# A change to a kernel

A Trainium2 kernel in raw Bass. Each change is traced through the code before it is run; then its result is given, and at the end why.

## The inputs

From the reference program:

~~~python
kernel_name = 'mk_conv_seq_d1_conv_nchw512_026e51'
_drawn_inputs = setup_inputs
def setup_inputs(seed: int = 0):
    np.random.seed(seed)
    _w = jnp.asarray
    def _rec_inputs():
        import jax
        import jax.numpy as jnp
        _gk = jax.random.key(seed)
        x = -0.000125 + 0.9999 * jax.random.normal(jax.random.fold_in(_gk, 1), (16, 512, 64, 64), jnp.float32)
        return x
    x = _rec_inputs()
    def _L0_conv_setup():
        import jax, jax.numpy as jnp
        import numpy as np
        B, C, H, W = (16, 512, 64, 64)
        CQ = C // 8
        NEG_INF = -1e+30
        key = jax.random.key(seed)
        ks = jax.random.split(key, 8)
        x = jax.random.normal(ks[0], (B, C, H, W), dtype=jnp.float32)
        Wq = jax.random.normal(ks[1], (CQ, C), dtype=jnp.float32) * 0.02
        bq = jnp.zeros((CQ,), dtype=jnp.float32)
        Wk = jax.random.normal(ks[2], (CQ, C), dtype=jnp.float32) * 0.02
        bk = jnp.zeros((CQ,), dtype=jnp.float32)
        Wv = jax.random.normal(ks[3], (C, C), dtype=jnp.float32) * 0.02
        bv = jnp.zeros((C,), dtype=jnp.float32)
        gamma = jnp.array([0.5], dtype=jnp.float32)
        return {'x': x, 'Wq': Wq, 'bq': bq, 'Wk': Wk, 'bk': bk, 'Wv': Wv, 'bv': bv, 'gamma': gamma}
    _L0_conv_all = _L0_conv_setup()
    _L0_conv_in = {k: v for k, v in _L0_conv_all.items() if k in ('Wq', 'bq', 'Wk', 'bk', 'Wv', 'bv', 'gamma', )}
    del _L0_conv_all
    return {
        "x": x,
        "L0_conv_Wq": _L0_conv_in["Wq"],
        "L0_conv_bq": _L0_conv_in["bq"],
        "L0_conv_Wk": _L0_conv_in["Wk"],
        "L0_conv_bk": _L0_conv_in["bk"],
        "L0_conv_Wv": _L0_conv_in["Wv"],
        "L0_conv_bv": _L0_conv_in["bv"],
        "L0_conv_gamma": _L0_conv_in["gamma"],
    }
def setup_inputs(seed=0):
    import zlib
    import numpy as np
    out = dict(_drawn_inputs(seed))
    spreads = {'L0_conv_bq': (0.0, 0.461), 'L0_conv_bk': (0.0, 0.8), 'L0_conv_bv': (0.0, 0.1)}
    factors = {}
    for name, (base, spread) in spreads.items():
        noise = np.random.default_rng([zlib.crc32(name.encode()), seed]).standard_normal(out[name].shape)
        drawn = base * np.exp(spread * noise) if base else spread * noise
        out[name] = jnp.asarray(drawn.astype(out[name].dtype))
    for name, factor in factors.items():
        out[name] = (out[name] * factor).astype(out[name].dtype)
    return out
~~~

## The kernel

This version passes the check below. Parts that the changes do not touch are left out, as marked.

~~~python
from contextlib import ExitStack
import concourse.bass as bass
from concourse import mybir
ALU = mybir.AluOpType
ACT = mybir.ActivationFunctionType
F32 = mybir.dt.float32
F32R = mybir.dt.float32r
F16 = mybir.dt.float16
I32 = mybir.dt.int32
AX_X = mybir.AxisListType.X
RMAX = bass.bass_isa.ReduceOp.max
P = 128
NEG_INF = -1e30
P_SCALE = 2.0 ** 12
V_EXP = 14
MANT = 1 << 23
def criss_cross(nc, x, wqk_t, bqk, wv_t, wv, bv, gamma, out):
    B, C, H, W = x.shape
    CH = C // P
    CQ = wqk_t.shape[1] // 2
    HALF = H // 2
    PIX = H * W
    assert CQ == 64 and H == W == 64 and C == CH * P and bqk.shape[0] == P
    UNITS = 8
    ROWS = HALF // UNITS
    SPLITS = HALF // 2
    GROUPS = HALF // 4
    SET = 8
    SETS = HALF // SET
    APPLY = [("row", g) for g in range(SETS)] + [("col", g) for g in range(SETS)]
    TILES = SET * len(APPLY)
    COL_FROM = HALF
    QUARTER = H // 4
    EXP_AT = 5
    EARLY = 2
    ALL_SPLITS = 2 * SPLITS - EARLY // 2
    QK_SLOTS = 4
    RING = 7
    BEHIND_V = [("col", 0), ("x", 0), ("col", 1), ("x", 1), ("col", 2), ("col", 3), ("x", 2), ("col", 4), ("col", 5),
                ("x", 3), ("col", 6)] + [("col", n) for n in range(RING, HALF // 2)] + \
        [("x", 4), ("x", 5), ("x", 6)]
    STORES = [(0, 0), (1, 0), (1, 1), (1, 2), (1, 3), (0, 1), ("x", 7), (0, 2), (0, 3)] + \
        [(c, q) for c in (2, 3) for q in range(4)]
    POOL_QK = (0, 4, 8, 12)
    AHEAD = 3
    SETS_AT = (24, 28)
    TURN_LATE = 1
    EARLY_AMAX = 1
    STATS = 12
    AMAX_STEPS = UNITS + 5
    PITCH = HALF + 2
    v_dram = nc.dram_tensor("v_dram", (2, H, PITCH, 2 * C), F16, kind="Internal").ap()
    with ExitStack() as ctx:
        def sb(name, shape, dt):
            return ctx.enter_context(nc.sbuf_tensor(name, shape, dt))
        def sem(name):
            return ctx.enter_context(nc.semaphore(name))
        wv_hi = sb("wv_hi", [P, CH, C], F32R)
        wv_lo = sb("wv_lo", [P, CH, C], F32R)
        wqk_hi = sb("wqk_hi", [P, CH, P], F32R)
        wqk_lo = sb("wqk_lo", [P, CH, P], F32R)
        wqk_whole = sb("wqk_whole", [P, CH, P], F32)
        split_lo = sb("split_lo", [P, 2, 2, CH, P], F32R)
        pt = sb("pt", [P, 2, 2, SET, P], F16)
        ident = sb("ident", [P, P], F32)
        own = sb("own", [P, 64], F32)
# ... lines 67 to 76 left out
        l1_all = sb("l1_all", [P, 1], F32)
        amax_u = sb("amax_u", [P, UNITS], F32)
        amax_p = sb("amax_p", [P, 32], F32)
        amax_lanes = sb("amax_lanes", [32, P], F32)
        amax_top = sb("amax_top", [32, 1], F32)
        bound = sb("bound", [P, 1], F32)
        expo = sb("expo", [P, 1], I32)
        v_mul = sb("v_mul", [P, 1], F32)
        v_inv = sb("v_inv", [P, 1], F32)
        out_mul = sb("out_mul", [P, 1], F32)
# ... lines 87 to 90 left out
        mj_col = sb("mj_col", [P, HALF], F32)
        r_row = sb("r_row", [P, HALF], F32)
        def shared(*tensors):
            made = []
            for name, shape, dt in tensors[:-1]:
                with nc.sbuf_tensor(name, shape, dt) as t:
                    made.append(t)
            name, shape, dt = tensors[-1]
            return made + [sb(name, shape, dt)]
        pt_whole, split_hi = shared(("pt_whole", [P, 2, SET, 64], F32), ("split_hi", [P, 2, 2, CH, P], F32R))
        pt_first, queries, v_ring = shared(("pt_first", [P, 2, SET, 64], F32), ("queries", [CQ, PIX], F32),
                                           ("v_ring", [P, RING, 2, CH, 2 * P], F16))
        more_hi, s_row = shared(("more_hi", [P, 2, 2, CH, P], F32R), ("s_row", [P, HALF, 64], F32))
        more_lo, s_col = shared(("more_lo", [P, 2, 2, CH, P], F32R), ("s_col", [P, HALF, 64], F32))
        with nc.sbuf_tensor("before_weights", [P, CH * PIX - 2 * CH * C], F32), \
                nc.sbuf_tensor("wv_t_sb", [P, CH, C], F32) as wv_t_sb, \
                nc.sbuf_tensor("wv_sb", [P, CH, C], F32) as wv_sb:
            pass
        xs, v_rows, keys, q_cols = [None] * 2, [None] * 2, [None] * 2, [None] * 2
        for region in (1, 0):
            m = 1 - region
            with nc.sbuf_tensor(f"keys{m}", [CQ, PIX], F32) as keys[m], \
                    nc.sbuf_tensor(f"q_cols{m}", [CQ, HALF, P], F32) as q_cols[m]:
# ... lines 114 to 116 left out
        def v_tile(m, t):
            row = HALF * (t % 2) + t - t % 2
            return ap(v_rows[m][:, 0, row, :], [(2 * H * W, CH), (1, 2 * P)])
        ps = ctx.enter_context(nc.psum_tensor("ps", [P, 8, 512], F32))
        S_BANK, V_BANK, QK_BANK, PT_BANK = 0, 4, 6, 4
        V_BANKS, S_BANKS = 4, 4
        OUT_BANKS = (0, 1, 2, 3, 6, 7)
        OUTS = len(OUT_BANKS)
        w_loaded = sem("w_loaded")
        w_rest_loaded = sem("w_rest_loaded")
        w_split = sem("w_split")
        consts = sem("consts")
        ident_zero = sem("ident_zero")
        ident_made = sem("ident_made")
        own_step = sem("own_step")
# ... lines 132 to 134 left out
        hi_split = sem("hi_split")
        lo_split = sem("lo_split")
        lo_split_pool = sem("lo_split_pool")
        qk_mm = sem("qk_mm")
# ... lines 139 to 145 left out
        scale_step = sem("scale_step")
# ... lines 147 to 149 left out
        v_mm = sem("v_mm")
# ... lines 151 to 160 left out
        added = sem("added")
        def ap(base, dims):
            return bass.AP(base.tensor, base.offset, [base.ap[0], *[list(d) for d in dims]])
        def x_rows(m, r, n):
            return ap(xs[m][:, 0, r, :], [(HALF * W, 2 * CH), (1, n * W)])
        def x_tiles(m, j):
            return ap(xs[m][:, 0, 2 * j, :], [(W, 2), (HALF * W, 2 * CH), (1, W)])
        def rows_of(s):
            return s if s < SPLITS else s - SPLITS + EARLY // 2
        def split_for_v(t):
            return 0 if t < EARLY else SPLITS + (t - EARLY) // 2
        def slot(part, s):
            if s < SPLITS and s % QK_SLOTS >= 2:
                return {"hi": more_hi, "lo": more_lo}[part][:, s % 2]
            return {"hi": split_hi, "lo": split_lo}[part][:, rows_of(s) % 2]
        def by_row(split):
            return split.rearrange("p r c (a w) -> p r (c a) w", a=2)
        def unit_pixels(part, i):
            return part[:, ROWS * P * i:ROWS * P * (i + 1)]
        def by_parity(part, i):
            return unit_pixels(part, i).rearrange("p (r e j) -> p r e j", e=2, j=HALF)
        def col_keys(t, part):
            return ap(part[:, 2 * t:2 * t + 1], [(W, H), (1, 2)])
        def unit_pairs(t, b, m, i):
            chans = t[b].rearrange("(c p) h w -> p c h w", p=P)
            rows = [slice(a * HALF + ROWS * i, a * HALF + ROWS * (i + 1)) for a in range(2)]
            return [(chans[:, :, r, :].rearrange("p c h w -> p c (h w)"),
                     xs[m][:, :, r, :].rearrange("p c h w -> p c (h w)")) for r in rows]
        def over_line(stats):
            return stats[:].unsqueeze(2).to_broadcast([P, HALF, 64])
        def v_bank(t):
            return ps[:, V_BANK + t % V_BANKS, :].rearrange("p (c n) -> p c n", n=P)
        def pt_bank(g):
            return S_BANK + g if g < 2 else PT_BANK + g % 2
        def transposed(g, a, k):
            pairs = ps[64 * k:64 * k + 64, pt_bank(g), 64 * a:64 * a + 1]
            return ap(pairs, [(P, SET // 2), (1, HALF), (HALF, 2)] if g < SETS else [(P, SET // 2), (2, HALF), (1, 2)])
        def placed(g, part, a, k):
            pairs = pt[64 * a:64 * a + 64, g % 2, part].rearrange("p (i k) n -> p i k n", k=2)
            return pairs[:, :, k, 64 * a:64 * a + 64].rearrange("p i (j e) -> p i j e", e=2)
        def whole(g):
            return pt_first[:, g] if g < 2 else pt_whole[:, g % 2]
        def placed_whole(g, a, k):
            return whole(g)[64 * a:64 * a + 64].rearrange("p (i k) (j e) -> p i k j e", k=2, e=2)[:, :, k]
        def is_split(s):
            return s >= SPLITS or s % 2 == 0
        def by_pool(s):
            return is_split(s) and (s >= SPLITS or s in POOL_QK)
        def by_vector(s):
            return is_split(s) and not by_pool(s)
        DVE_SPLITS = sum(by_vector(s) for s in range(ALL_SPLITS))
        POOL_SPLITS = sum(by_pool(s) for s in range(ALL_SPLITS))
        HI_SPLITS = DVE_SPLITS + POOL_SPLITS
        def wait_hi_split(eng, b, s):
            eng.wait_ge(hi_split, b * HI_SPLITS + sum(is_split(r) for r in range(s + 1)))
        def wait_lo_split(eng, b, s):
            if by_pool(s):
                n = sum(by_pool(r) for r in range(s + 1))
                eng.wait_ge(lo_split_pool, b * POOL_SPLITS + n)
            else:
                n = sum(by_vector(r) for r in range(s + 1))
                eng.wait_ge(lo_split, b * DVE_SPLITS + n)
        def split_low(eng, b, m, s):
            wait_hi_split(eng, b, s)
            if s < SPLITS:
                eng.wait_ge(x_loaded[s // 2], b * 32 + 32)
            slot_free(eng, b, s)
            eng.tensor_tensor(by_row(slot("lo", s)), x_tiles(m, rows_of(s)), by_row(slot("hi", s)).bitcast(F32),
                              ALU.subtract).then_inc(lo_split_pool if by_pool(s) else lo_split, 1)
        def slot_free(eng, b, s):
            if s < QK_SLOTS:
                return
            j = rows_of(s)
            if s == QK_SLOTS:
                eng.wait_ge(v_mm, b * HALF + EARLY)
            elif s < SPLITS:
                eng.wait_ge(qk_mm, b * SPLITS + s - QK_SLOTS + 1)
            elif j <= 2:
                eng.wait_ge(qk_mm, b * SPLITS + SPLITS - QK_SLOTS + j % 2 + 1)
            else:
                eng.wait_ge(v_mm, b * HALF + 2 * j - 2)
        block = ctx.enter_context(nc.Block())
        @block.sync
        def _(sp):
            def load(b, m, i):
                for src, dst in unit_pairs(x, b, m, i):
                    sp.dma_start(dst, src).then_inc(x_loaded[i], 16)
            sp.dma_start(wqk_whole[:], wqk_t.rearrange("(c p) n -> p c n", p=P)).then_inc(w_loaded, 16)
            sp.dma_start(bqk_sb[:], bqk).then_inc(w_loaded, 16)
            sp.dma_start(wv_t_sb[:], wv_t.rearrange("(c p) n -> p c n", p=P)).then_inc(w_loaded, 16)
            load(0, 0, 0)
            sp.dma_start(gamma_sb[:], gamma).then_inc(w_rest_loaded, 16)
            sp.dma_start(bv_sb[:], bv).then_inc(w_rest_loaded, 16)
            sp.dma_start(wv_sb[:], wv.rearrange("(c p) n -> p c n", p=P)).then_inc(w_rest_loaded, 16)
            for i in range(1, UNITS):
                load(0, 0, i)
            def column_tiles(b, n):
                if n >= RING:
                    sp.wait_ge(out_mm, b * TILES + COL_FROM + 2 * (n - RING) + 2)
                sp.dma_start(v_ring[:, n % RING].rearrange("p t c s -> p (t c s)"),
                             v_dram[:, :, 2 * n:2 * n + 2, :].rearrange("a h t c -> (a h) (t c)")
                             ).then_inc(col_loaded[n % RING], 16)
            def next_unit(b, m, i):
                sp.wait_ge(out_mm, b * TILES + ROWS * (i + 1))
                load(b + 1, 1 - m, i)
            def store(b, m, c, q):
                rows = slice(QUARTER * q, QUARTER * (q + 1))
                chans = out[b].rearrange("(c p) h w -> c p h w", p=P)
                sp.dma_start(chans[c, :, rows, :].rearrange("p h w -> p (h w)"),
                             xs[m][:, c, rows, :].rearrange("p h w -> p (h w)")).then_inc(stored[c][q], 16)
            def image(b, m, following):
                for t in range(HALF):
                    sp.wait_ge(v_hi, b * HALF + t + 1)
                    sp.wait_ge(v_lo, b * HALF + t + 1)
                    for a in range(2):
                        for side in range(2):
                            first = 64 * a + side
                            sp.dma_start(v_dram[side, 2 * t + a, 0:HALF, :].rearrange("w (c s) -> w c s", c=CH),
                                         v_tile(m, t)[first:first + W - side:2]).then_inc(v_stored, 16)
                sp.wait_ge(v_stored, b * (HALF * 64) + HALF * 64)
                sp.wait_ge(pt_lo, b * len(APPLY) + 2)
                for what, n in BEHIND_V:
                    if what == "col":
                        column_tiles(b, n)
                    elif following:
                        next_unit(b, m, n)
                sp.wait_ge(added, b * TILES + TILES)
                for what, n in STORES:
                    if what == "x" and following:
                        next_unit(b, m, n)
                    elif what != "x":
                        store(b, m, what, n)
            if B > 2:
                with sp.Fori(0, B - 2, 2) as b:
                    for m in range(2):
                        image(b + m, m, True)
            image(B - 2, 0, True)
            image(B - 1, 1, False)
            for q in range(4):
                sp.wait_ge(stored[0][q], 16 * B + 16)
            for c in range(1, CH):
                sp.wait_ge(stored[c][0], 64 * B + 16)
        @block.tensor
        def _(pe):
            pe.wait_ge(w_split, 4)
            pe.wait_ge(consts, 4)
            pe.wait_ge(ident_made, 1)
            def products(dst, chunks):
                for c, (lh, ll, rh, rl) in enumerate(chunks):
                    pe.matmul(dst, lh, rh, start=(c == 0), stop=False)
                    pe.matmul(dst, lh, rl, start=False, stop=False)
                    last = pe.matmul(dst, ll, rh, start=False, stop=(c == CH - 1))
                return last
            def split_ready(b, s):
                wait_hi_split(pe, b, s)
                wait_lo_split(pe, b, s)
            def v_tiles(b, start, end):
                for t in range(start, end):
                    hi, lo = (slot(part, split_for_v(t))[:, t % 2] for part in ("hi", "lo"))
                    if t % 2 == 0:
                        split_ready(b, split_for_v(t))
                    if t >= V_BANKS:
                        pe.wait_ge(v_lo, b * HALF + t - V_BANKS + 1)
                    elif t >= V_BANKS - 2:
                        pe.wait_ge(q_made, b * UNITS + UNITS - (V_BANKS - 1 - t))
                        pe.wait_ge(k_made, b * UNITS + UNITS - (V_BANKS - 1 - t))
                    last = products(ps[:, V_BANK + t % V_BANKS, :],
                                    [(hi[:, c], lo[:, c], wv_hi[:, c], wv_lo[:, c]) for c in range(CH)])
                    last.then_inc(v_mm, 1)
            def image(b, m):
                for s in range(SPLITS):
# ... lines 332 to 339 left out
                    else:
                        pe.wait_ge(x_loaded[s // 2], b * 32 + 32)
                        for c in range(CH):
                            chunk = ap(xs[m][:, c, 2 * s, :], [(W, 2), (HALF * W, 2), (1, W)])
                            last = pe.matmul(dst, wqk_whole[:, c], chunk, start=(c == 0), stop=(c == CH - 1))
                    last.then_inc(qk_mm, 1)
                    if s == 0:
                        v_tiles(b, 0, EARLY)
                for n in range(2 * GROUPS):
                    if n < GROUPS:
                        pe.wait_ge(q_made, b * UNITS + n + 1)
# ... lines 351 to 353 left out
                    if n >= S_BANKS:
                        pe.wait_ge(s_out, b * 2 * GROUPS + n - S_BANKS + 1)
                    for k in range(4):
                        t = 4 * (n % GROUPS) + k
# ... lines 358 to 364 left out
                def transposes(g):
                    kind, n = APPLY[g]
                    src = s_row if kind == "row" else s_col
                    if g in (2, 3):
                        pe.wait_ge(v_lo, b * HALF + HALF - V_BANKS + g % 2 + 1)
                    for k in range(SET // 2):
                        t = SET * n + 2 * k
                        last = pe.transpose(ps[:, pt_bank(g), P * k:P * k + P],
                                            src[:, t:t + 2, :].rearrange("p k u -> p (k u)"), ident[:])
                    last.then_inc(pt_mm, 1)
                v_tiles(b, EARLY, SETS_AT[0])
                pe.wait_ge(probs, b * 2 + 1)
                transposes(0)
                v_tiles(b, *SETS_AT)
# ... lines 379 to 418 left out
        def _(act):
            act.wait_ge(w_loaded, 16 * 3)
            act.activation(wqk_hi[:], wqk_whole[:], ACT.Copy).then_inc(w_split, 1)
            act.activation(wv_hi[:], wv_t_sb[:], ACT.Copy).then_inc(w_split, 1)
            def split(b, m, s):
                if s < SPLITS and s % 2 == 0:
                    act.wait_ge(x_loaded[s // 2], b * 32 + 32)
                slot_free(act, b, s)
                act.activation(by_row(slot("hi", s)), x_tiles(m, rows_of(s)), ACT.Copy).then_inc(hi_split, 1)
            def image(b, m):
                for s in range(AHEAD):
                    if is_split(s):
                        split(b, m, s)
                for i in range(UNITS):
                    for s in (2 * i + AHEAD, 2 * i + AHEAD + 1):
                        if s < SPLITS + 2 and is_split(s):
                            split(b, m, s)
                    act.wait_ge(qk_mm, b * SPLITS + 2 * i + 2)
                    act.activation(by_parity(queries, i),
                                   ap(ps[0:CQ, QK_BANK + i % 2, 0:1], [(W, 2 * ROWS), (1, 2), (2, HALF)]),
                                   ACT.Identity, bias=bqk_sb[0:CQ, :]).then_inc(q_made, 1)
                for n in range(2 * GROUPS):
                    act.wait_ge(s_mm, b * 2 * GROUPS + n + 1)
                    dst = s_row if n < GROUPS else s_col
                    half_step, step = (64, 1) if n < GROUPS else (1, 2)
                    for a in range(2):
                        src = ap(ps[64 * a:64 * a + 64, S_BANK + n % S_BANKS, half_step * a:half_step * a + 1],
                                 [(P, 4), (step, 64)])
                        t = 4 * (n % GROUPS)
                        last = act.activation(dst[64 * a:64 * a + 64, t:t + 4, :], src, ACT.Copy)
                    last.then_inc(s_out, 1)
                def probabilities_out(g):
                    act.wait_ge(pt_mm, b * len(APPLY) + g + 1)
                    if g >= 2:
                        act.wait_ge(out_mm, b * TILES + SET * (g - 1))
                        act.wait_ge(pt_lo, b * len(APPLY) + g - 1)
                    for semaphore, dst in ((pt_hi, lambda a, k: placed(g, 0, a, k)),
                                           (pt_out, lambda a, k: placed_whole(g, a, k))):
                        for k in range(2):
                            for a in range(2):
                                last = act.activation(dst(a, k), transposed(g, a, k), ACT.Copy)
                        last.then_inc(semaphore, 1)
                act.wait_ge(scale_step, b * 4 + 3)
                for c in (2, 3):
                    act.wait_ge(stored[c][0], b * 64 + 16)
                for j in range(SPLITS):
                    for t in (2 * j, 2 * j + 1):
                        act.wait_ge(v_mm, b * HALF + t + 1)
                        act.activation(v_tile(m, t)[:, :, 0:P], v_bank(t), ACT.Copy,
                                       scale=v_mul[:, 0:1]).then_inc(v_hi, 1)
                    if 1 <= j < SPLITS - 2:
                        split(b, m, split_for_v(2 * j + 4))
                    if 2 * j in SETS_AT:
                        probabilities_out(SETS_AT.index(2 * j))
                    if j % 2 == 1:
                        wait_lo_split(act, b, split_for_v(2 * j))
                        for c in range(CH):
                            place = ap(xs[m][:, c, ROWS * (j // 2), :], [(HALF * W, 2), (1, ROWS * W)])
                            last = act.activation(place, place, ACT.Identity, bias=gbv[:, c:c + 1])
                        last.then_inc(biased, 1)
                    if j in (EXP_AT, EXP_AT + 1):
                        n = j - EXP_AT
                        act.wait_ge(shifted, b * 2 + n + 1)
                        s = (s_row, s_col)[n]
                        act.activation(s[:], s[:], ACT.Exp).then_inc(exped, 1)
                for g in range(2, len(APPLY)):
                    probabilities_out(g)
                act.wait_ge(pt_lo, b * len(APPLY) + len(APPLY))
# ... lines 487 to 490 left out
        def _(dve):
            dve.memset(pt[:], 0.0).then_inc(consts, 1)
            dve.memset(amax_p[:], 0.0).then_inc(consts, 1)
            dve.memset(neg_inf[:], NEG_INF).then_inc(consts, 1)
            dve.wait_ge(w_loaded, 16 * 3)
            dve.wait_ge(w_split, 2)
            dve.tensor_tensor(wqk_lo[:], wqk_whole[:], wqk_hi[:].bitcast(F32), ALU.subtract).then_inc(w_split, 1)
            dve.tensor_tensor(wv_lo[:], wv_t_sb[:], wv_hi[:].bitcast(F32), ALU.subtract).then_inc(w_split, 1)
            dve.wait_ge(w_rest_loaded, 16 * 3)
            dve.tensor_reduce(l1[:], wv_sb[:], AX_X, ALU.add, apply_absolute_value=True).then_inc(l1_step, 1)
            dve.wait_ge(l1_step, 1)
            dve.tensor_reduce(l1p[:], l1[:], AX_X, ALU.max).then_inc(l1_step, 1)
            dve.tensor_scalar(gbv[:], bv_sb[:], gamma_sb[:, 0:1], None, ALU.mult).then_inc(consts, 1)
            dve.tensor_scalar(gsc[:], gamma_sb[:], 1.0 / P_SCALE, None, ALU.mult).then_inc(l1_step, 1)
            dve.wait_ge(l1_step, 4)
            dve.wait_ge(own_step, 4)
            dve.wait_ge(consts, 4)
            def swap(dst, src):
                for q, r in ((0, 0), (1, 2), (2, 1), (3, 3)):
                    last = dve.transpose(dst[32 * r:32 * r + 32, :], src[32 * q:32 * q + 32, :])
                return last
            def image(b, m):
                def split_next(s):
                    if s < SPLITS and by_vector(s):
                        split_low(dve, b, m, s)
                def step(n):
                    dve.wait_ge(stat, b * STATS + n)
                def amax_of_unit(i):
                    dve.wait_ge(x_loaded[i], b * 32 + 32)
                    dve.tensor_reduce(amax_u[:, i:i + 1], x_rows(m, ROWS * i, ROWS), mybir.AxisListType.XY, ALU.max,
                                      apply_absolute_value=True).then_inc(amax_step, 1)
# ... lines 522 to 544 left out
                dve.tensor_scalar(mj_row[0:32, :], amax_top[:].to_broadcast([32, 32]), 1.0, None,
                                  ALU.mult).then_inc(amax_step, 1)
                dve.wait_ge(amax_step, b * AMAX_STEPS + UNITS + 4)
                for q in range(4):
                    last = dve.transpose(mj_col[32 * q:32 * q + 32, :], mj_row[0:32, :])
                last.then_inc(amax_step, 1)
                dve.wait_ge(amax_step, b * AMAX_STEPS + UNITS + 5)
                dve.tensor_scalar(bound[:], mj_col[:, 0:1], l1_all[:, 0:1], 2.0 ** -90, ALU.mult,
                                  ALU.max).then_inc(scale_step, 1)
                dve.wait_ge(scale_step, b * 4 + 1)
                dve.tensor_scalar(expo[:], bound[:].bitcast(I32), 0x7F800000, None,
                                  ALU.bitwise_and).then_inc(scale_step, 1)
                dve.wait_ge(scale_step, b * 4 + 2)
                dve.tensor_scalar(v_inv[:].bitcast(I32), expo[:], float(-V_EXP * MANT), None, ALU.add)
                dve.tensor_scalar(v_mul[:].bitcast(I32), expo[:], -1.0, float((254 + V_EXP) * MANT), ALU.mult,
                                  ALU.add).then_inc(scale_step, 1)
                dve.wait_ge(scale_step, b * 4 + 3)
                dve.tensor_scalar(out_mul[:], v_inv[:], gsc[:, 0:1], None, ALU.mult).then_inc(scale_step, 1)
                for j in range(SPLITS):
                    for t in (2 * j, 2 * j + 1):
                        if t == 0:
                            dve.wait_ge(s_out, b * 2 * GROUPS + 2 * GROUPS)
                        dve.wait_ge(v_hi, b * HALF + t + 1)
                        dve.scalar_tensor_tensor(out=v_tile(m, t)[:, :, P:2 * P], in0=v_bank(t),
                                                 scalar=v_mul[:, 0:1], in1=v_tile(m, t)[:, :, 0:P], op0=ALU.mult,
                                                 op1=ALU.subtract).then_inc(v_lo, 1)
                    if j == 0:
                        dve.tensor_reduce(m_row[:], s_row[:], AX_X, ALU.max).then_inc(stat, 1)
                    if j == 1:
                        dve.copy_predicated(s_col[:], ap(own[:], [(0, HALF), (1, 64)]).bitcast(I32),
# ... lines 575 to 588 left out
                    if j == EXP_AT + 2:
# ... lines 590 to 600 left out
                        step(11)
                        swap(mj_col, mj_row).then_inc(stat, 1)
                        step(12)
                    if j in (EXP_AT + 3, EXP_AT + 4):
                        s, r = ((s_row, mj_row), (s_col, mj_col))[j - EXP_AT - 3]
                        dve.tensor_tensor(s[:], s[:], over_line(r), ALU.mult).then_inc(probs, 1)
                dve.wait_ge(biased, b * UNITS + UNITS)
                dve.wait_ge(scale_step, b * 4 + 4)
                for t in range(HALF):
                    dve.wait_ge(out_mm, b * TILES + t + 1)
                    place = x_rows(m, t, 1)
                    sums = ps[:, OUT_BANKS[t % OUTS], :].rearrange("p (c n) -> p c n", n=W)
                    dve.scalar_tensor_tensor(out=place, in0=sums, scalar=out_mul[:, 0:1], in1=place,
                                             op0=ALU.mult, op1=ALU.add).then_inc(added, 1)
                dve.wait_ge(added, b * TILES + COL_FROM)
                for t in range(0, HALF, 2):
# ... lines 617 to 626 left out
        def _(pool):
# ... lines 628 to 645 left out
            def wait(semaphore, value, n):
                pool.wait_ge(semaphore, value)
                pool.tensor_tensor(tick[:, n:n + 1], zero[:], zero[:], ALU.add)
            def image(b, m):
                def turn_q(i):
                    pool.wait_ge(q_made, b * UNITS + i + 1)
                    if i == 0:
                        pool.wait_ge(stored[1][0], b * 64 + 16)
                    for a in range(2):
                        src = ap(queries[:, ROWS * P * i + W * a:ROWS * P * i + W * a + 1],
                                 [(P, ROWS), (HALF, 2), (1, HALF)])
                        dst = ap(q_cols[m][:, 0, HALF * a + ROWS * i:HALF * a + ROWS * i + 1],
                                 [(1, ROWS), (64, 2), (P, HALF)])
                        last = pool.tensor_tensor(dst, src, ap(zero[0:CQ], [(0, ROWS), (0, 2), (0, HALF)]), ALU.add)
                    last.then_inc(q_turned, 1)
                def split_next(s):
                    if by_pool(s) and s < SPLITS + 2:
                        split_low(pool, b, m, s)
                for s in range(AHEAD):
                    split_next(s)
                for i in range(UNITS):
                    split_next(2 * i + AHEAD)
                    split_next(2 * i + AHEAD + 1)
                    if i >= TURN_LATE:
                        turn_q(i - TURN_LATE)
                for i in range(UNITS - TURN_LATE, UNITS):
                    turn_q(i)
                for s in range(SPLITS + 2, ALL_SPLITS):
                    split_low(pool, b, m, s)
                for g in range(len(APPLY)):
                    if g == 0:
                        pool.wait_ge(lo_split_pool, (b + 1) * POOL_SPLITS)
                    pool.wait_ge(pt_hi, b * len(APPLY) + g + 1)
                    pool.wait_ge(pt_out, b * len(APPLY) + g + 1)
                    for a in range(2):
                        half = slice(64 * a, 64 * a + 64)
                        high, low = (pt[half, g % 2, part, :, half] for part in range(2))
                        last = pool.tensor_tensor(low, whole(g)[half], high, ALU.subtract)
                    last.then_inc(pt_lo, 1)
# ... lines 685 to 687 left out
_OUT = ((16, 512, 64, 64), "float32")
def kernel(x, L0_conv_Wq, L0_conv_bq, L0_conv_Wk, L0_conv_bk, L0_conv_Wv, L0_conv_bv, L0_conv_gamma):
# ... lines 690 to 704 left out
    args = [nc.dram_tensor(name, a.shape, mybir.dt.from_np(a.dtype), kind="ExternalInput").ap()
            for name, a in arrays.items()]
    shape, dtype = _OUT
    args.append(nc.dram_tensor("out_dram", shape, mybir.dt.from_np(np.dtype(dtype)), kind="ExternalOutput").ap())
# ... lines 709 to 711 left out
~~~

## The check

Each version is built for the chip and then run in the instruction-level simulator with its race detector on. The run must end, and the outputs must be finite and agree with the reference within bounds. A version can fail by a data race, a semaphore race, a deadlock, NaN or inf, wrong values, a read of memory that it has not written, or a refusal by the build. The simulator fills memory that was never written with NaN and refuses most reads of bytes that still belong to an earlier tile.

## Change 1, to the kernel above

~~~diff
--- before.py
+++ after.py
@@ -32,8 +32,8 @@
     COL_FROM = HALF
     QUARTER = H // 4
     EXP_AT = 5
-    EARLY = 2
-    ALL_SPLITS = 2 * SPLITS - EARLY // 2
+    ALL_SPLITS = 2 * SPLITS
+    TOP = 14
     QK_SLOTS = 4
     RING = 7
     BEHIND_V = [("col", 0), ("x", 0), ("col", 1), ("x", 1), ("col", 2), ("col", 3), ("x", 2), ("col", 4), ("col", 5),
@@ -45,7 +45,9 @@
     AHEAD = 3
     SETS_AT = (24, 28)
     TURN_LATE = 1
-    EARLY_AMAX = 1
+    EARLY_AMAX = 5
+    SPLITS_AT = GROUPS + 4
+    SCALE_STEPS = 9
     STATS = 12
     AMAX_STEPS = UNITS + 5
     PITCH = HALF + 2
@@ -55,12 +57,11 @@
             return ctx.enter_context(nc.sbuf_tensor(name, shape, dt))
         def sem(name):
             return ctx.enter_context(nc.semaphore(name))
-        wv_hi = sb("wv_hi", [P, CH, C], F32R)
-        wv_lo = sb("wv_lo", [P, CH, C], F32R)
+        wv_hi = sb("wv_hi", [P, CH, C], F16)
+        wv_lo = sb("wv_lo", [P, CH, C], F16)
         wqk_hi = sb("wqk_hi", [P, CH, P], F32R)
         wqk_lo = sb("wqk_lo", [P, CH, P], F32R)
         wqk_whole = sb("wqk_whole", [P, CH, P], F32)
-        split_lo = sb("split_lo", [P, 2, 2, CH, P], F32R)
         pt = sb("pt", [P, 2, 2, SET, P], F16)
         ident = sb("ident", [P, P], F32)
         own = sb("own", [P, 64], F32)
@@ -80,6 +81,11 @@
         amax_lanes = sb("amax_lanes", [32, P], F32)
         amax_top = sb("amax_top", [32, 1], F32)
         bound = sb("bound", [P, 1], F32)
+        x_top, x_expo = sb("x_top", [P, 1], F32), sb("x_expo", [P, 1], I32)
+        x_mul, x_inv = sb("x_mul", [P, 1], F32), sb("x_inv", [P, 1], F32)
+        w_top, w_expo = sb("w_top", [P, 1], F32), sb("w_expo", [P, 1], I32)
+        w_mul, w_inv = sb("w_mul", [P, 1], F32), sb("w_inv", [P, 1], F32)
+        v_raw = sb("v_raw", [P, 1], F32)
         expo = sb("expo", [P, 1], I32)
         v_mul = sb("v_mul", [P, 1], F32)
         v_inv = sb("v_inv", [P, 1], F32)
@@ -97,9 +103,12 @@
                     made.append(t)
             name, shape, dt = tensors[-1]
             return made + [sb(name, shape, dt)]
-        pt_whole, split_hi = shared(("pt_whole", [P, 2, SET, 64], F32), ("split_hi", [P, 2, 2, CH, P], F32R))
+        half_lo, split_lo = shared(("half_lo", [P, 2, 2, CH, P], F16), ("split_lo", [P, 2, 2, CH, P], F32R))
+        pt_whole, half_hi, split_hi = shared(("pt_whole", [P, 2, SET, 64], F32), ("half_hi", [P, 2, 2, CH, P], F16),
+                                             ("split_hi", [P, 2, 2, CH, P], F32R))
         pt_first, queries, v_ring = shared(("pt_first", [P, 2, SET, 64], F32), ("queries", [CQ, PIX], F32),
                                            ("v_ring", [P, RING, 2, CH, 2 * P], F16))
+        scaled = sb("scaled", [P, 2, 2 * CH, W], F32)
         more_hi, s_row = shared(("more_hi", [P, 2, 2, CH, P], F32R), ("s_row", [P, HALF, 64], F32))
         more_lo, s_col = shared(("more_lo", [P, 2, 2, CH, P], F32R), ("s_col", [P, HALF, 64], F32))
         with nc.sbuf_tensor("before_weights", [P, CH * PIX - 2 * CH * C], F32), \
@@ -125,6 +134,9 @@
         w_loaded = sem("w_loaded")
         w_rest_loaded = sem("w_rest_loaded")
         w_split = sem("w_split")
+        wv_step = sem("wv_step")
+        x_scaled = sem("x_scaled")
+        x_times = sem("x_times")
         consts = sem("consts")
         ident_zero = sem("ident_zero")
         ident_made = sem("ident_made")
@@ -166,15 +178,19 @@
         def x_tiles(m, j):
             return ap(xs[m][:, 0, 2 * j, :], [(W, 2), (HALF * W, 2 * CH), (1, W)])
         def rows_of(s):
-            return s if s < SPLITS else s - SPLITS + EARLY // 2
+            return s % SPLITS
         def split_for_v(t):
-            return 0 if t < EARLY else SPLITS + (t - EARLY) // 2
+            return SPLITS + t // 2
         def slot(part, s):
             if s < SPLITS and s % QK_SLOTS >= 2:
                 return {"hi": more_hi, "lo": more_lo}[part][:, s % 2]
-            return {"hi": split_hi, "lo": split_lo}[part][:, rows_of(s) % 2]
+            if s >= SPLITS:
+                return {"hi": half_hi, "lo": half_lo}[part][:, s % 2]
+            return {"hi": split_hi, "lo": split_lo}[part][:, s % 2]
         def by_row(split):
             return split.rearrange("p r c (a w) -> p r (c a) w", a=2)
+        def by_line(half):
+            return half.rearrange("p c (a w) -> p (c a) w", a=2)
         def unit_pixels(part, i):
             return part[:, ROWS * P * i:ROWS * P * (i + 1)]
         def by_parity(part, i):
@@ -205,11 +221,12 @@
         def is_split(s):
             return s >= SPLITS or s % 2 == 0
         def by_pool(s):
-            return is_split(s) and (s >= SPLITS or s in POOL_QK)
+            return is_split(s) and (s in POOL_QK or s > SPLITS and s % 4)
         def by_vector(s):
             return is_split(s) and not by_pool(s)
         DVE_SPLITS = sum(by_vector(s) for s in range(ALL_SPLITS))
         POOL_SPLITS = sum(by_pool(s) for s in range(ALL_SPLITS))
+        POOL_HALVES = sum(by_pool(s) for s in range(SPLITS, ALL_SPLITS))
         HI_SPLITS = DVE_SPLITS + POOL_SPLITS
         def wait_hi_split(eng, b, s):
             eng.wait_ge(hi_split, b * HI_SPLITS + sum(is_split(r) for r in range(s + 1)))
@@ -225,18 +242,33 @@
             if s < SPLITS:
                 eng.wait_ge(x_loaded[s // 2], b * 32 + 32)
             slot_free(eng, b, s)
-            eng.tensor_tensor(by_row(slot("lo", s)), x_tiles(m, rows_of(s)), by_row(slot("hi", s)).bitcast(F32),
-                              ALU.subtract).then_inc(lo_split_pool if by_pool(s) else lo_split, 1)
+            if s < SPLITS:
+                done = eng.tensor_tensor(by_row(slot("lo", s)), x_tiles(m, s), by_row(slot("hi", s)).bitcast(F32),
+                                         ALU.subtract)
+            else:
+                hi_rows, lo_rows = (by_row(slot(part, s)) for part in ("hi", "lo"))
+                if by_pool(s):
+                    before = sum(by_pool(r) for r in range(SPLITS, s))
+                    eng.wait_ge(lo_split_pool, b * POOL_SPLITS + sum(by_pool(r) for r in range(s)))
+                    eng.tensor_tensor(scaled[:], x_tiles(m, rows_of(s)), ap(x_mul[:], [(0, 2), (0, 2 * CH), (0, W)]),
+                                      ALU.mult).then_inc(x_times, 1)
+                    eng.wait_ge(x_times, b * POOL_HALVES + before + 1)
+                    done = eng.tensor_tensor(lo_rows, scaled[:], hi_rows, ALU.subtract)
+                else:
+                    for r in range(2):
+                        done = eng.scalar_tensor_tensor(out=by_line(slot("lo", s)[:, r]),
+                                                        in0=x_rows(m, 2 * rows_of(s) + r, 1), scalar=x_mul[:, 0:1],
+                                                        in1=by_line(slot("hi", s)[:, r]), op0=ALU.mult,
+                                                        op1=ALU.subtract)
+            done.then_inc(lo_split_pool if by_pool(s) else lo_split, 1)
         def slot_free(eng, b, s):
             if s < QK_SLOTS:
                 return
             j = rows_of(s)
-            if s == QK_SLOTS:
-                eng.wait_ge(v_mm, b * HALF + EARLY)
-            elif s < SPLITS:
+            if s < SPLITS:
                 eng.wait_ge(qk_mm, b * SPLITS + s - QK_SLOTS + 1)
-            elif j <= 2:
-                eng.wait_ge(qk_mm, b * SPLITS + SPLITS - QK_SLOTS + j % 2 + 1)
+            elif j < 2:
+                eng.wait_ge(qk_mm, b * SPLITS + SPLITS - QK_SLOTS + 1)
             else:
                 eng.wait_ge(v_mm, b * HALF + 2 * j - 2)
         block = ctx.enter_context(nc.Block())
@@ -302,7 +334,7 @@
                 sp.wait_ge(stored[c][0], 64 * B + 16)
         @block.tensor
         def _(pe):
-            pe.wait_ge(w_split, 4)
+            pe.wait_ge(w_split, 2)
             pe.wait_ge(consts, 4)
             pe.wait_ge(ident_made, 1)
             def products(dst, chunks):
@@ -343,8 +375,6 @@
                             chunk = ap(xs[m][:, c, 2 * s, :], [(W, 2), (HALF * W, 2), (1, W)])
                             last = pe.matmul(dst, wqk_whole[:, c], chunk, start=(c == 0), stop=(c == CH - 1))
                     last.then_inc(qk_mm, 1)
-                    if s == 0:
-                        v_tiles(b, 0, EARLY)
                 for n in range(2 * GROUPS):
                     if n < GROUPS:
                         pe.wait_ge(q_made, b * UNITS + n + 1)
@@ -372,7 +402,8 @@
                         last = pe.transpose(ps[:, pt_bank(g), P * k:P * k + P],
                                             src[:, t:t + 2, :].rearrange("p k u -> p (k u)"), ident[:])
                     last.then_inc(pt_mm, 1)
-                v_tiles(b, EARLY, SETS_AT[0])
+                pe.wait_ge(wv_step, 5)
+                v_tiles(b, 0, SETS_AT[0])
                 pe.wait_ge(probs, b * 2 + 1)
                 transposes(0)
                 v_tiles(b, *SETS_AT)
@@ -419,25 +450,32 @@
         def _(act):
             act.wait_ge(w_loaded, 16 * 3)
             act.activation(wqk_hi[:], wqk_whole[:], ACT.Copy).then_inc(w_split, 1)
-            act.activation(wv_hi[:], wv_t_sb[:], ACT.Copy).then_inc(w_split, 1)
             def split(b, m, s):
                 if s < SPLITS and s % 2 == 0:
                     act.wait_ge(x_loaded[s // 2], b * 32 + 32)
                 slot_free(act, b, s)
-                act.activation(by_row(slot("hi", s)), x_tiles(m, rows_of(s)), ACT.Copy).then_inc(hi_split, 1)
+                if s < SPLITS:
+                    act.activation(by_row(slot("hi", s)), x_tiles(m, s), ACT.Copy).then_inc(hi_split, 1)
+                else:
+                    act.activation(by_row(slot("hi", s)), x_tiles(m, rows_of(s)), ACT.Copy,
+                                   scale=x_mul[:, 0:1]).then_inc(hi_split, 1)
             def image(b, m):
                 for s in range(AHEAD):
                     if is_split(s):
                         split(b, m, s)
                 for i in range(UNITS):
                     for s in (2 * i + AHEAD, 2 * i + AHEAD + 1):
-                        if s < SPLITS + 2 and is_split(s):
+                        if s < SPLITS and is_split(s):
                             split(b, m, s)
                     act.wait_ge(qk_mm, b * SPLITS + 2 * i + 2)
                     act.activation(by_parity(queries, i),
                                    ap(ps[0:CQ, QK_BANK + i % 2, 0:1], [(W, 2 * ROWS), (1, 2), (2, HALF)]),
                                    ACT.Identity, bias=bqk_sb[0:CQ, :]).then_inc(q_made, 1)
                 for n in range(2 * GROUPS):
+                    if n == SPLITS_AT:
+                        act.wait_ge(x_scaled, b + 1)
+                        for s in (SPLITS, SPLITS + 1):
+                            split(b, m, s)
                     act.wait_ge(s_mm, b * 2 * GROUPS + n + 1)
                     dst = s_row if n < GROUPS else s_col
                     half_step, step = (64, 1) if n < GROUPS else (1, 2)
@@ -458,7 +496,7 @@
                             for a in range(2):
                                 last = act.activation(dst(a, k), transposed(g, a, k), ACT.Copy)
                         last.then_inc(semaphore, 1)
-                act.wait_ge(scale_step, b * 4 + 3)
+                act.wait_ge(scale_step, b * SCALE_STEPS + 8)
                 for c in (2, 3):
                     act.wait_ge(stored[c][0], b * 64 + 16)
                 for j in range(SPLITS):
@@ -466,7 +504,7 @@
                         act.wait_ge(v_mm, b * HALF + t + 1)
                         act.activation(v_tile(m, t)[:, :, 0:P], v_bank(t), ACT.Copy,
                                        scale=v_mul[:, 0:1]).then_inc(v_hi, 1)
-                    if 1 <= j < SPLITS - 2:
+                    if j < SPLITS - 2:
                         split(b, m, split_for_v(2 * j + 4))
                     if 2 * j in SETS_AT:
                         probabilities_out(SETS_AT.index(2 * j))
@@ -493,9 +531,8 @@
             dve.memset(amax_p[:], 0.0).then_inc(consts, 1)
             dve.memset(neg_inf[:], NEG_INF).then_inc(consts, 1)
             dve.wait_ge(w_loaded, 16 * 3)
-            dve.wait_ge(w_split, 2)
+            dve.wait_ge(w_split, 1)
             dve.tensor_tensor(wqk_lo[:], wqk_whole[:], wqk_hi[:].bitcast(F32), ALU.subtract).then_inc(w_split, 1)
-            dve.tensor_tensor(wv_lo[:], wv_t_sb[:], wv_hi[:].bitcast(F32), ALU.subtract).then_inc(w_split, 1)
             dve.wait_ge(w_rest_loaded, 16 * 3)
             dve.tensor_reduce(l1[:], wv_sb[:], AX_X, ALU.add, apply_absolute_value=True).then_inc(l1_step, 1)
             dve.wait_ge(l1_step, 1)
@@ -503,6 +540,18 @@
             dve.tensor_scalar(gbv[:], bv_sb[:], gamma_sb[:, 0:1], None, ALU.mult).then_inc(consts, 1)
             dve.tensor_scalar(gsc[:], gamma_sb[:], 1.0 / P_SCALE, None, ALU.mult).then_inc(l1_step, 1)
             dve.wait_ge(l1_step, 4)
+            dve.tensor_scalar(w_top[:], l1_all[:], 2.0 ** -90, None, ALU.max).then_inc(wv_step, 1)
+            dve.wait_ge(wv_step, 1)
+            dve.tensor_scalar(w_expo[:], w_top[:].bitcast(I32), 0x7F800000, None, ALU.bitwise_and).then_inc(wv_step, 1)
+            dve.wait_ge(wv_step, 2)
+            dve.tensor_scalar(w_inv[:].bitcast(I32), w_expo[:], float(-TOP * MANT), None, ALU.add)
+            dve.tensor_scalar(w_mul[:].bitcast(I32), w_expo[:], -1.0, float((254 + TOP) * MANT), ALU.mult,
+                              ALU.add).then_inc(wv_step, 1)
+            dve.wait_ge(wv_step, 3)
+            dve.tensor_scalar(wv_hi[:], wv_t_sb[:], w_mul[:, 0:1], None, ALU.mult).then_inc(wv_step, 1)
+            dve.wait_ge(wv_step, 4)
+            dve.scalar_tensor_tensor(out=wv_lo[:], in0=wv_t_sb[:], scalar=w_mul[:, 0:1], in1=wv_hi[:], op0=ALU.mult,
+                                     op1=ALU.subtract).then_inc(wv_step, 1)
             dve.wait_ge(own_step, 4)
             dve.wait_ge(consts, 4)
             def swap(dst, src):
@@ -549,18 +598,31 @@
                     last = dve.transpose(mj_col[32 * q:32 * q + 32, :], mj_row[0:32, :])
                 last.then_inc(amax_step, 1)
                 dve.wait_ge(amax_step, b * AMAX_STEPS + UNITS + 5)
+                dve.tensor_scalar(x_top[:], mj_col[:, 0:1], 2.0 ** -90, None, ALU.max).then_inc(scale_step, 1)
                 dve.tensor_scalar(bound[:], mj_col[:, 0:1], l1_all[:, 0:1], 2.0 ** -90, ALU.mult,
                                   ALU.max).then_inc(scale_step, 1)
-                dve.wait_ge(scale_step, b * 4 + 1)
+                dve.wait_ge(scale_step, b * SCALE_STEPS + 2)
+                dve.tensor_scalar(x_expo[:], x_top[:].bitcast(I32), 0x7F800000, None,
+                                  ALU.bitwise_and).then_inc(scale_step, 1)
                 dve.tensor_scalar(expo[:], bound[:].bitcast(I32), 0x7F800000, None,
                                   ALU.bitwise_and).then_inc(scale_step, 1)
-                dve.wait_ge(scale_step, b * 4 + 2)
-                dve.tensor_scalar(v_inv[:].bitcast(I32), expo[:], float(-V_EXP * MANT), None, ALU.add)
-                dve.tensor_scalar(v_mul[:].bitcast(I32), expo[:], -1.0, float((254 + V_EXP) * MANT), ALU.mult,
+                dve.wait_ge(scale_step, b * SCALE_STEPS + 4)
+                dve.tensor_scalar(x_mul[:].bitcast(I32), x_expo[:], -1.0, float((254 + TOP) * MANT), ALU.mult,
+                                  ALU.add).then_inc(x_scaled, 1)
+                split_low(dve, b, m, SPLITS)
+                dve.tensor_scalar(x_inv[:].bitcast(I32), x_expo[:], float(-TOP * MANT), None,
                                   ALU.add).then_inc(scale_step, 1)
-                dve.wait_ge(scale_step, b * 4 + 3)
+                dve.tensor_scalar(v_inv[:].bitcast(I32), expo[:], float(-V_EXP * MANT), None,
+                                  ALU.add).then_inc(scale_step, 1)
+                dve.tensor_scalar(v_raw[:].bitcast(I32), expo[:], -1.0, float((254 + V_EXP) * MANT), ALU.mult,
+                                  ALU.add).then_inc(scale_step, 1)
+                dve.wait_ge(scale_step, b * SCALE_STEPS + 7)
+                dve.tensor_scalar(v_mul[:], v_raw[:], x_inv[:, 0:1], w_inv[:, 0:1], ALU.mult,
+                                  ALU.mult).then_inc(scale_step, 1)
                 dve.tensor_scalar(out_mul[:], v_inv[:], gsc[:, 0:1], None, ALU.mult).then_inc(scale_step, 1)
                 for j in range(SPLITS):
+                    if j < SPLITS - 2 and by_vector(SPLITS + j + 2):
+                        split_low(dve, b, m, SPLITS + j + 2)
                     for t in (2 * j, 2 * j + 1):
                         if t == 0:
                             dve.wait_ge(s_out, b * 2 * GROUPS + 2 * GROUPS)
@@ -605,7 +667,7 @@
                         s, r = ((s_row, mj_row), (s_col, mj_col))[j - EXP_AT - 3]
                         dve.tensor_tensor(s[:], s[:], over_line(r), ALU.mult).then_inc(probs, 1)
                 dve.wait_ge(biased, b * UNITS + UNITS)
-                dve.wait_ge(scale_step, b * 4 + 4)
+                dve.wait_ge(scale_step, b * SCALE_STEPS + 9)
                 for t in range(HALF):
                     dve.wait_ge(out_mm, b * TILES + t + 1)
                     place = x_rows(m, t, 1)
@@ -659,7 +721,7 @@
                         last = pool.tensor_tensor(dst, src, ap(zero[0:CQ], [(0, ROWS), (0, 2), (0, HALF)]), ALU.add)
                     last.then_inc(q_turned, 1)
                 def split_next(s):
-                    if by_pool(s) and s < SPLITS + 2:
+                    if by_pool(s) and s < SPLITS:
                         split_low(pool, b, m, s)
                 for s in range(AHEAD):
                     split_next(s)
@@ -670,8 +732,9 @@
                         turn_q(i - TURN_LATE)
                 for i in range(UNITS - TURN_LATE, UNITS):
                     turn_q(i)
-                for s in range(SPLITS + 2, ALL_SPLITS):
-                    split_low(pool, b, m, s)
+                for s in range(SPLITS + 1, ALL_SPLITS):
+                    if by_pool(s):
+                        split_low(pool, b, m, s)
                 for g in range(len(APPLY)):
                     if g == 0:
                         pool.wait_ge(lo_split_pool, (b + 1) * POOL_SPLITS)
~~~

### Trace

1. Diff inventory, in order.
- Constants: `EARLY` goes, `ALL_SPLITS` = 32, `TOP` = 14, `EARLY_AMAX` = 5, `SPLITS_AT` = 12, `SCALE_STEPS` = 9.
- `wv_hi`/`wv_lo` become F16. New scale tensors are [P,1]. `half_lo` overlays `split_lo`, `half_hi` overlays `split_hi` and `pt_whole`, and `scaled` is new.
- New semaphores are `wv_step`, `x_scaled`, `x_times`.
- `rows_of`, `split_for_v`, `slot`, `by_line`, `by_pool`, `split_low` and `slot_free` change.
- PE: `w_split` wait is 2, early V tiles go, `wv_step` wait 5 arrives.
- ACT: wv split goes, scaled fp16 high parts arrive, two of them at n=12.
- DVE: weight scaling, x scaling, its share of the low parts.
- Pool: scaled low parts for s>16.

2. Space. The weights shrink by 2 x 4096 B; `scaled` adds 2x8x64x4 = 4096 B, and nine [P,1] tensors are small. The halves lie inside existing slots, so the total falls.

3. Counts. For s<16 the split ones are 0,2,...,14: Pool has 0,4,8,12 and DVE has 2,6,10,14. For s>=16, `s > SPLITS and s % 4` gives DVE 16,20,24,28 and Pool the other 12. So DVE_SPLITS=8, POOL_SPLITS=16, POOL_HALVES=12, HI_SPLITS=24. ACT emits 0,2 in the `AHEAD` loop, 4..14 in the unit loop, 16,17 at n=12, and 18..31 at j=0..13 (`j < SPLITS - 2`). That is 24, in ascending order. Pool emits 0,4,8,12, then 17,18,19,21,...,31, also 16. The printed DVE calls give 16 before the j loop and 20,24,28 at j=2,6,10, eight with the QK four, whose calling lines are partly left out.

4. QK slots. For s=4 the wait is now `qk_mm` b*16+1: slot 0 of `split_hi` was read by matmul s=0, which is value 1. s=8 waits 5, s=12 waits 9, s=6 waits 3. Each equals its predecessor's product.

5. Does a half overwrite a live QK slot? One half tensor is 4096 B, exactly slot 0 of the 8192 B `split_hi` or `split_lo`. Slot 0's users are s=0,4,8,12, and slot 1 has none since odd s are not split. `qk_mm` 13 covers s=12, so both halves are free under `SPLITS - QK_SLOTS + 1`. For j>=2, slot j%2 was read by tiles 2j-4 and 2j-3, and `v_mm` 2j-2 covers them.

6. `pt_whole` over `half_hi`. ACT writes it at g>=2, after waiting `v_mm` 32. PE had awaited both parts of every split before those tiles, so Pool and DVE have finished reading too. In the next image ACT writes `split_hi` after `pt_lo` b*8+8, so Pool has left `pt_whole`. Low part s=0 follows that high part, hence also PE's reads of `half_lo`.

7. Scale semaphore. x_top, bound make 2; x_expo, expo 4; x_inv, v_inv, v_raw 7; v_mul 8; out_mul 9. `x_mul` raises `x_scaled` instead. Waits 2, 4, 7, 8 and 9 each sit at the right point. Who orders `x_mul` before DVE's own scalar read in `split_low(dve, b, m, SPLITS)`? `wait_hi_split` for 16 does: ACT raised it only after `x_scaled` b+1. Pool gets the same chain. The Trainium skill's VectorE page warns that a same-engine scalar read needs a semaphore; this path has one. `v_mul` in DVE's V pass is covered through `v_hi`, after ACT's wait for 8.

8. Setup on DVE. `l1_all` is awaited by `l1_step` 4, then `wv_step` steps 1..5 with waits 1,2,3,4 before each dependent read. `w_inv` has no increment but precedes `w_mul` on the strict FIFO and is read far later. `w_split` now totals 2, matching PE. PE awaits `wv_step` 5 before V tile 0. `wv_t_sb` lies at F32 elements 12288 on of region 1, under V channel 3 of image 0; could ACT overwrite it early? ACT writes V after `v_mm`, which follows `wv_step` 5, so the weight read is over.

9. Values. With max|x| near 5.6, E=129 and x_mul=2^(141-129)=2^12; |x|x_mul < 2^15, within fp16. The largest L1 row of wv is about 9, E=130, w_mul=2^11, and each |w| is below the L1 bound, so this is also < 2^15. x_inv=2^-12 and w_inv=2^-11. `v_raw * x_inv * w_inv` returns the former scale exactly. The fp32 constant 268*2^23 is exact and each sum fits int32. High plus low gives about 22 bits, ample against the former split.

10. Pool path. `scaled` is rewritten only after `lo_split_pool` reaches the number of earlier Pool splits (4 for s=17, 15 for s=31). The subtract waits `x_times` b*12+before+1: 1 first, 12 last. The broadcast of `x_mul` is [2,8,64] like `scaled`. No PSUM operand.
 DVE's form: `by_line` is [P,8,64] and `x_rows(...,1)` is [8,64]. Shapes agree, fp16 output goes to SBUF. Matmuls take fp16 on both sides, 512 fp32 columns, one bank.

11. x order. ACT's QK splits waited all eight `x_loaded` units, and the others follow `hi_split`. Can the in-place bias at odd j run over a DVE low read? At j=5 the wait names s=21 (Pool), while s=20 is DVE's. But ACT has awaited `v_mm` for tiles 8 and 9, and PE awaited low part 20 before tile 8. This closes for j=1, 9 and 13 as well.

12. Deadlock. ACT at n=12 waits for DVE's x scale. The printed scale chain waits only on its own steps, with no `s_out`; DVE then waits for high part 16, made right after. PE does not stall on `s_out` meanwhile: it waits there for at most b*16+12, which ACT has raised before its n=12. Pool's `turn_q` precedes its V halves, so column scores do not need them.
 At j=2 DVE waits for high part 20, made after `v_mm` 6; tile 5 needs `v_lo` 2, and DVE has done 4. At j=6, ACT must pass its first `shifted` wait at j=5. The line raising `shifted` is left out; a shift at or before the end of DVE's j=5 suffices, and the sum at `EXP_AT + 2` wants both. At j=10 tile 21 needs `v_lo` 18 and 20 are done.

13. Banks. V tiles 0,1 use banks 4,5, last read by ACT for g=6,7. PE reaches them after high part 16 of the next image, later on ACT. Tiles 2,3 use 6,7, guarded by `q_made`/`k_made` 7 and 8. `EARLY_AMAX` is used in left-out lines; `amax_of_unit` waits only for loads, which do not need DVE's current image.

14. Weighing. No fault is met in the printed lines. The riskiest access is the fp16 half in slot 0 of the QK split, closed by `qk_mm` at `SPLITS - QK_SLOTS + 1`. Remaining doubt lies in the left-out uses of `EARLY_AMAX` and `shifted`. The forecast is a pass.

Verdict before the run: it passes the check (chance of passing: 85 in 100).

### Result

The version deadlocked.

~~~text
DeadlockException: Deadlock detected!
simulate(): machine quiescent with 7 timeline(s) still parked — deadlock:
  Core 0: PL waits for an instruction of its own.
  The program has branches, so an instruction said to be still to come may never run.
  Core 0: PL is stuck at I-13746 (TensorTensor, kernel.py:253): lo_split_pool (Sem128) is 6 and must be >= 7. PL I-13631 (TensorTensor, kernel.py:246) adds 1 on each pass of its loop, and PL is stuck in that loop at I-13746; 63 more instructions would add to it.
  Core 0: DVE is stuck at I-11471 (RegisterAlu, just before kernel.py:259): hi_split (Sem126) is 12 and must be >= 13. ACT I-9228 (Activation, kernel.py:458) adds 1 on each pass of its loop, and ACT is stuck in that loop at I-9431; 95 more instructions would add to it.
  Core 0: PE is stuck at I-1987 (RegisterAlu, just before kernel.py:342): lo_split_pool (Sem128) is 6 and must be >= 7. PL I-13631 (TensorTensor, kernel.py:246) adds 1 on each pass of its loop, and PL is stuck in that loop at I-13746; 63 more instructions would add to it.
  Core 0: ACT is stuck at I-9431 (Activation, kernel.py:505): v_mm (Sem141) is 4 and must be >= 5. PE I-1933 (Matmult, kernel.py:344) adds 1 on each pass of its loop, and PE is stuck in that loop at I-1987; 127 more instructions would add to it.
  Core 0: SP is stuck at I-116 (EventSemaphore, just before kernel.py:310): v_hi (Sem142) is 4 and must be >= 5. ACT I-9402 (Activation, kernel.py:505) adds 1 on each pass of its loop, and ACT is stuck in that loop at I-9431; 127 more instructions would add to it.
~~~

## Trying a fix

Pool stops at the `scaled` product, wanting `lo_split_pool` 7 with 6 reached. Six low parts are done: 0, 4, 8, 12, 17, 18, so it stands at s=19. The changed `by_pool` returns `s % 4` itself, and the sums add residues: 4+1+2 = 7 where six splits exist. Pool thus waits for its own increment. PE wants the same 7 for split 18, ACT `v_mm` 5 for tile 4, SP `v_hi` 5, and DVE `hi_split` 13 for split 20. Step 3 counted the residues as ones. `POOL_SPLITS` is really 28, `POOL_HALVES` 24 and `HI_SPLITS` 36, instead of 16, 12 and 24. A repair must make the predicate count one per split; mending it in `by_pool` corrects every sum and per-image base at once. No other printed predicate yields a number.

~~~diff
--- before.py
+++ after.py
@@ -222,5 +222,5 @@
             return s >= SPLITS or s % 2 == 0
         def by_pool(s):
-            return is_split(s) and (s in POOL_QK or s > SPLITS and s % 4)
+            return is_split(s) and (s in POOL_QK or s > SPLITS and s % 4 != 0)
         def by_vector(s):
             return is_split(s) and not by_pool(s)
~~~

With a boolean, s=19 waits for 6, which 17 and 18 already supply, and PE waits for 6 at split 18. The totals become 16 Pool, 12 halves and 24 high parts, matching what is emitted per image. Assignment of splits to engines is unchanged. The remaining risk is a fault beyond tile 4 that the deadlock hid, in later images or the left-out uses of `EARLY_AMAX` and `shifted`; none appears in the printed lines. Chance of passing: 84 in 100.

The patched version passed the check.

The run confirms the boolean predicate and the whole check on the simulator; the patched version was not run on a chip. The patch cures the fault: each threshold now equals the increments that the engines issue. It adds no order and gives up nothing, since DVE keeps s=16, 20, 24 and 28 and Pool the other twelve. The pass also ends the forecast's doubt about the left-out uses of `EARLY_AMAX` and `shifted` under this check.

## Why change 1 failed

The rule is Python's: `and` and `or` return an operand, not a truth value. An `if` and the `not` in `by_vector` accept a remainder, while `sum` adds it. The kernel before the change was safe because `s >= SPLITS or s in POOL_QK` was boolean. The unreachable thresholds are built into the program, so a chip would hang as well (not run).

The trace in hindsight. Step 3 went wrong by assuming that `sum` counts what `if` accepts; DVE_SPLITS=8 holds because `not by_pool(s)` is a bool.

Step 10 inherits this. In the failing version "4 for s=17, 15 for s=31" is 4 and 25, and the `x_times` wait for s=31 is 22 above the image's base, not 12. At s=19 that wait would be 4 with only three increments possible, so Pool would hang there too. Evaluating the printed sum at s=19 would have shown 7 against the six increments before it.

Step 12 looked for cycles between engines with the wrong counts, and so passed tile 4. Step 14's "No fault is met in the printed lines" falls with step 3. In the patched version the counts of steps 3 and 10 are the true ones.

To carry over. When a predicate is both tested by `if` and summed for semaphore thresholds, evaluate its return value, not its truth: `and`/`or` ending in `s % 4` makes the sum exceed the increments.
